# A change to a kernel

A Trainium2 kernel in Tile for eight cores. Each change is traced through the code before it is run; then its result is given, and at the end why.

## The inputs

From the reference program:

~~~python
kernel_name = 'mk_cond_seq_d2_seqx_r4_d7d582'
~~~

The reference program's inputs, by name, type and shape, before any split over the cores:

~~~text
x: bfloat16 [2, 1024, 256]
cond_1024: bfloat16 [2, 256]
L0_cond_W_mod: bfloat16 [256, 1536]
L0_cond_b_mod: bfloat16 [1536]
L0_cond_W_qkv: bfloat16 [256, 3072]
L0_cond_W_out: bfloat16 [1024, 256]
L0_cond_b_out: bfloat16 [256]
L0_cond_W1: bfloat16 [256, 1024]
L0_cond_b1: bfloat16 [1024]
L0_cond_W2: bfloat16 [1024, 256]
L0_cond_b2: bfloat16 [256]
L1_cond_norm_g: bfloat16 [256]
L1_cond_norm_b: bfloat16 [256]
L1_cond_Wq: bfloat16 [256, 256]
L1_cond_bq: bfloat16 [256]
L1_cond_Wk: bfloat16 [256, 256]
L1_cond_bk: bfloat16 [256]
L1_cond_Wv: bfloat16 [256, 256]
L1_cond_bv: bfloat16 [256]
L1_cond_emb_W: bfloat16 [256, 512]
L1_cond_emb_b: bfloat16 [512]
L1_cond_sn_g: bfloat16 [256]
L1_cond_sn_b: bfloat16 [256]
L1_cond_out_W: bfloat16 [256, 256]
L1_cond_out_b: bfloat16 [256]
~~~

## The kernel

This version passes the check below. Parts that the changes do not touch are left out, as marked.

~~~python
from contextlib import ExitStack
from concourse import bass, mybir
from concourse.libnrt import get_dma_mask_from_physical, logical_to_physical_core_id
from concourse.masks import make_identity
BF = mybir.dt.bfloat16
F32 = mybir.dt.float32
ALU = mybir.AluOpType
ACTF = mybir.ActivationFunctionType
AX = mybir.AxisListType
ET = mybir.EngineType
GROUP = [list(range(8))]
EPS = 1e-5
SET_LN_EXP, SET_GELU, SET_SILU = 6, 10, 18
SUM_LO, SUM_HI = 1e-22, 1e22
def input_shard_spec():
    return {"x": ("core_a", None, None), "cond_1024": ("core_a", None)}
def kernel(tc, ins, outs):
    nc = tc.nc
    with ExitStack() as ctx:
        const = ctx.enter_context(tc.sbuf_pool(name="const", bufs=1))
        wk = ctx.enter_context(tc.sbuf_pool(name="wk", bufs=2))
        ctx.enter_context(tc.manual_schedule())
        P = lambda shape, dt, name: const.tile(shape, dt, name=name)
        dma = nc.sync.dma_start
        def load_table(i):
            nc.scalar.add_instruction(mybir.InstLoadActFuncSet(
                name=nc.get_next_instruction_name(), engine=ET.Activation, act_func_set_id=i))
        RB = P([128, 3072], BF, "RB")
# ... lines 29 to 35 left out
        nc.gpsimd.affine_select(out=bm[:], in_=bm[:], compare_op=ALU.is_ge, fill=0.0, base=0,
                                pattern=[[-16, 8]], channel_multiplier=1)
        nc.gpsimd.affine_select(out=bm[:], in_=bm[:], compare_op=ALU.is_ge, fill=0.0, base=15,
                                pattern=[[16, 8]], channel_multiplier=-1)
        nc.gpsimd.memset(RB[:], 0.0)
        xt = P([128, 2, 4, 256], BF, "xt")
        xv = ins["x"][0, :, :].rearrange("(g h p) f -> p h g f", p=128, h=2)
        zero = P([128, 512], BF, "zero")
        nc.vector.memset(zero[:], 0.0)
        bmod = P([128, 1536], BF, "bmod")
        nc.vector.memset(bmod[:], 0.0)
        wmod1 = P([128, 2, 512], BF, "wmod1")
        wmod_v = ins["L0_cond_W_mod"][:, :].rearrange("(c p) n -> p c n", p=128)
        wqkv_v = ins["L0_cond_W_qkv"][:, :].rearrange("(c p) n -> p c n", p=128)
        row = lambda name: ins[name][:].rearrange("(a n) -> a n", a=1)
        nc.scalar.dma_start(out=xt[:, 0, 0:2, :], in_=xv[:, 0, 0:2, :])
        dma(out=xt[:, 0, 2:4, :], in_=xv[:, 0, 2:4, :])
        dma(out=wmod1[:], in_=wmod_v[:, :, 0:512])
        nc.scalar.dma_start(out=bmod[0:1, :], in_=row("L0_cond_b_mod"))
        load_table(SET_LN_EXP)
        dma(out=xt[:, 1, :, :], in_=xv[:, 1, :, :])
        pid = nc.sync.partition_id()
        gidx = pid % 4
        wqkv = P([128, 3, 2, 256], BF, "wqkv")
# ... lines 60 to 64 left out
        def load_bc(key, src):
            bcr[key] = P([128, 256], BF, "bc_" + key)
            dma(out=bcr[key][:], in_=src.to_broadcast([128, 256]))
        load_bc("b_gmsa", row("L0_cond_b_mod")[:, 512:768])
        load_bc("b_gmlp", row("L0_cond_b_mod")[:, 1280:1536])
        wout = P([128, 8, 256], BF, "wout")
        dma(out=wout[:], in_=ins["L0_cond_W_out"][:, :].rearrange("(k p) n -> p k n", p=128))
        load_bc("b_out", row("L0_cond_b_out"))
        xown = P([128, 2, 256], BF, "xown")
        dma(out=xown[:], in_=ins["x"][0, bass.ds(gidx * 256, 256), :].rearrange("(h p) f -> p h f", p=128))
        embw = P([128, 2, 512], BF, "embw")
        dma(out=embw[:], in_=ins["L1_cond_emb_W"][:, :].rearrange("(c p) n -> p c n", p=128))
        rows = {}
        off = 0
        for nm, n in (("L1_cond_emb_b", 512), ("L1_cond_norm_g", 256), ("L1_cond_norm_b", 256),
                      ("L1_cond_sn_g", 256), ("L1_cond_sn_b", 256), ("L0_cond_b1", 1024), ("L1_cond_bq", 256),
                      ("L1_cond_bv", 256)):
            rows[nm] = RB[:, off:off + n]
            dma(out=RB[0:1, off:off + n], in_=row(nm))
            off += n
        w1 = P([128, 2, 1024], BF, "w1")
        dma(out=w1[:], in_=ins["L0_cond_W1"][:, :].rearrange("(c p) n -> p c n", p=128))
        load_bc("b2", row("L0_cond_b2"))
        load_bc("gate", ins["cond_1024"][:, :])
        load_bc("out_b", row("L1_cond_out_b"))
        w2 = P([128, 8, 256], BF, "w2")
        dma(out=w2[:], in_=ins["L0_cond_W2"][:, :].rearrange("(k p) n -> p k n", p=128))
        lw = {}
        for nm in ("Wk", "Wv", "Wq", "out_W"):
            lw[nm] = P([128, 2, 256], BF, "l_" + nm)
            dma(out=lw[nm][:], in_=ins["L1_cond_" + nm][:, :].rearrange("(c p) n -> p c n", p=128))
        wall = P([128, 2, 3072], BF, "wall")
        dma(out=wall[:], in_=wqkv_v)
# ... lines 98 to 103 left out
        par = P([128, 2], F32, "par")
        def f_par():
            nc.vector.tensor_reduce(out=par[:], in_=bm[:].rearrange("p (a i) -> p i a", i=2), axis=AX.X, op=ALU.add)
        vv = P([128, 2, 8, 33], BF, "vv")
# ... lines 108 to 113 left out
        attn = ExitStack()
        ps = attn.enter_context(tc.psum_pool(name="ps", bufs=2))
        S_ = lambda shape=[128, 1024], dt=F32: ps.tile(shape, dt, name="s", tag="s", bufs=2)
        O_ = lambda: ps.tile([128, 2, 512], F32, name="o", tag="o", bufs=1)
        M_ = lambda shape=[128, 512], dt=F32: ps.tile(shape, dt, name="m", tag="m", bufs=2)
        mm = nc.tensor.matmul
        wu = S_()[:, 0:512]
        def warm(n):
            for _ in range(n):
                mm(wu, lhsT=zero[:, 0:128], rhs=zero[:], start=True, stop=True)
        warm(6)
        pid_pe = nc.tensor.partition_id()
        b4_pe = (pid_pe // 4) * 4
        gidx_pe = pid_pe % 4
        def colmm(out, r, off, first):
            mm(out, lhsT=r[:, off:off + 128], rhs=ones128[:, 0:1], start=first, stop=True, skip_group_check=True)
        xn = P([128, 2, 4, 256], BF, "xn")
        xnT = P([128, 2, 1024], BF, "xnT")
# ... lines 132 to 134 left out
        def stats(h, gs):
            st = wk.tile([128, 4, 6], F32, name="st")
            for g in gs:
                nc.vector.bn_stats(out=st[:, g, :], in_=xt[:, h, g, :])
            for g in gs:
                nc.vector.bn_aggr(out=mv[:, h, g, :], in_=st[:, g, :])
        def rstd(h):
            nc.scalar.activation(out=rs[:, h, :], in_=mv[:, h, :, 1], func=ACTF.Ln, bias=epsc[:])
            nc.scalar.activation(out=rs[:, h, :], in_=rs[:, h, :], func=ACTF.Exp, scale=-0.5)
# ... lines 144 to 149 left out
        se = wk.tile([128, 2], F32, name="se")
# ... lines 151 to 156 left out
        def neg_mr(h):
            nc.vector.scalar_tensor_tensor(out=nmr[:, h, :], in0=mv[:, h, :, 0], scalar=-1.0, in1=rs[:, h, :],
                                           op0=ALU.mult, op1=ALU.mult)
        def norm_dve(h, g):
            nc.vector.tensor_scalar(out=xn[:, h, g, :], in0=xt[:, h, g, :], scalar1=mv[:, h, g, 0:1],
                                    scalar2=rs[:, h, g:g + 1], op0=ALU.subtract, op1=ALU.mult)
        def norm_act(h, g):
            nc.scalar.activation(out=xn[:, h, g, :], in_=xt[:, h, g, :], func=ACTF.Identity,
                                 scale=rs[:, h, g:g + 1], bias=nmr[:, h, g:g + 1])
# ... lines 166 to 168 left out
        norm_dve(0, 0)
        nc.vector.tensor_scalar(out=se[:], in0=se[:], scalar1=1.0, scalar2=None, op0=ALU.add)
        norm_dve(0, 1)
        nc.vector.reciprocal(out=se[:], in_=se[:])
# ... lines 173 to 178 left out
        for j in range(4):
            for c in range(2):
                mm(pm[:, j:j + 1], lhsT=wmod1[:, c, j * 128:(j + 1) * 128], rhs=sc_own[:, c:c + 1],
                   start=False, stop=True, skip_group_check=True)
        modc = P([128, 4], F32, "modc")
        nc.vector.tensor_copy(out=modc[:, 0:2], in_=pm[:, 0:2])
        nc.vector.tensor_scalar(out=modc[:, 2:4], in0=pm[:, 2:4], scalar1=1.0, scalar2=None, op0=ALU.add)
        def transp(h, c, t):
            for g in range(4):
                nc.tensor.transpose(t[:, g * 128:(g + 1) * 128], xn[:, h, g, c * 128:(c + 1) * 128], ident[:])
        def modulate(h, c, t, eng):
            o = xnT[:, c, h * 512:(h + 1) * 512]
            if eng == "d":
                nc.vector.tensor_scalar(out=o, in0=t[:, 0:512], scalar1=modc[:, 2 + c:3 + c], scalar2=modc[:, c:c + 1],
                                        op0=ALU.mult, op1=ALU.add)
            else:
                nc.scalar.activation(out=o, in_=t[:, 0:512], func=ACTF.Identity, scale=modc[:, 2 + c:3 + c],
                                     bias=modc[:, c:c + 1])
# ... lines 197 to 200 left out
        def modpart(c, lo, hi, eng):
            o = xnT[:, c, lo:hi]
            if eng == "d":
                nc.vector.tensor_scalar(out=o, in0=tE[c][:, lo:hi], scalar1=modc[:, 2 + c:3 + c],
                                        scalar2=modc[:, c:c + 1], op0=ALU.mult, op1=ALU.add)
            else:
                nc.scalar.activation(out=o, in_=tE[c][:, lo:hi], func=ACTF.Identity, scale=modc[:, 2 + c:3 + c],
                                     bias=modc[:, c:c + 1])
# ... lines 209 to 211 left out
        ve = wk.tile([128, 4], F32, name="ve4")
        nc.vector.tensor_scalar(out=ve[:], in0=mv[:, 1, :, 1], scalar1=EPS, scalar2=None, op0=ALU.add)
        nc.gpsimd.tensor_tensor(out=rs[:, 1, :], in0=ve[:], in1=mhalf[:, 0:1].to_broadcast([128, 4]), op=ALU.pow)
        QT = [P([128, 1024], BF, f"QT{p}") for p in range(2)]
        KT = [P([128, 1024], BF, f"KT{p}") for p in range(2)]
        V = P([128, 8, 4, 65], BF, "V")
        nc.gpsimd.memset(V[:, :, :, 64:65], 1.0)
        steps = {}
        def qk(p, s, h, eng="d", part=None):
            key = ("qk", p, s, h)
            if part != 1:
                steps[key] = M_()
            t = steps[key]
            for c in range(2) if part is None else (part,):
                mm(t[:], lhsT=wqkv[:, s, c, p * 128:(p + 1) * 128], rhs=xnT[:, c, h * 512:(h + 1) * 512],
                   start=(c == 0), stop=(c == 1))
            if part == 0:
                return
            dst = (QT if s == 0 else KT)[p][:, h * 512:(h + 1) * 512]
            if eng == "a":
                nc.scalar.copy(out=dst, in_=t[:])
            else:
                nc.vector.tensor_copy(out=dst, in_=t[:])
        def vtile(t2, part=None):
            if part != 1:
                steps[t2] = M_()
            t = steps[t2]
            for i in range(2) if part is None else (part,):
                for c in range(2):
                    mm(t[:, i * 256:(i + 1) * 256], lhsT=xnT[:, c, (t2 * 2 + i) * 128:(t2 * 2 + i + 1) * 128],
                       rhs=wqkv[:, 2, c, :], start=(c == 0), stop=(c == 1))
            if part == 0:
                return
            nc.vector.tensor_copy(out=V[:, t2 * 2:t2 * 2 + 2, :, 0:64],
                                  in_=t[:].rearrange("p (a h d) -> p a h d", a=2, h=4))
        qk(0, 1, 0, "d")
        qk(0, 0, 0, "a")
        vtile(0)
        for g in range(4):
            norm_dve(1, g)
        units = [(h, p, kt) for p in range(2) for h in range(2) for kt in range(8)]
        NU = len(units)
        st_s, st_p = {}, {}
        acc = {}
        OTr = {}
        def emit_s(u):
            h, p, kt = units[u]
            s = S_()
            for e in range(2):
                r = slice(e * 64, (e + 1) * 64)
                mm(s[:, e * 512:(e + 1) * 512], lhsT=KT[p][r, kt * 128:(kt + 1) * 128],
                   rhs=QT[p][r, h * 512:(h + 1) * 512], start=True, stop=True)
            st_s[u] = s
        def emit_exp(u):
            pe = wk.tile([128, 1024], BF, name="pexp", bufs=5)
            nc.scalar.activation(out=pe[:], in_=st_s.pop(u)[:], func=ACTF.Exp, scale=0.125)
            st_p[u] = pe
        def emit_pv(u):
            h, p, kt = units[u]
            if kt == 0:
                acc[(h, p)] = O_()
            o = acc[(h, p)][:, :, 0:260].rearrange("q e (c d) -> q e c d", c=4)
            for e in range(2):
                for c in range(4):
                    mm(o[:, e, c, :], lhsT=st_p[u][:, e * 512 + c * 128:e * 512 + (c + 1) * 128],
                       rhs=V[:, kt, p * 2 + e, :], start=(kt == 0 and c == 0), stop=(kt == 7), skip_group_check=True)
        rall = P([128, 4, 2, 4], F32, "rall")
        def emit_norm(hp):
            o = acc.pop(hp)[:, :, 0:260].rearrange("q e (c d) -> q e c d", c=4)
            r = rall[:, hp[0] * 2 + hp[1], :, :]
            nc.vector.reciprocal(out=r, in_=o[:, :, :, 64])
            on = wk.tile([128, 4, 2, 64], BF, name="on")
            nc.vector.tensor_tensor(out=on[:].rearrange("q c e d -> q e c d"), in0=o[:, :, :, 0:64],
                                    in1=r.unsqueeze(3).to_broadcast([128, 2, 4, 64]), op=ALU.mult)
            return on
        def emit_send(hp, on, dve=(), guard=None):
            t = M_([128, 4, 128], BF)
            for c in range(4):
                nc.tensor.transpose(t[:, c, :], on[:, c, :, :].rearrange("q e d -> q (e d)"), ident[:])
            for f in dve:
                f()
            ot = ots[hp[0] * 2 + hp[1]]
            nc.vector.tensor_copy(out=ot[:, bass.ds(b4_dve, 4), :], in_=t[:])
            d = P([128, 8, 128], BF, f"OTr{hp[0]}{hp[1]}")
            OTr[hp] = d
            with tc.collective(replica_groups=GROUP, shared_outs=[d[:]] + ([fg[:]] if guard else []),
                               sems=2 if guard else 1) as cc:
                inc = cc.remote_dma_broadcast_einops(d[:], ot[:], remote_sem=cc.sems[0], rearrange="R p S f -> S p R f")
                if guard:
                    guard()
                    inc2 = cc.remote_dma_broadcast_einops(fg[:], fl[:], remote_sem=cc.sems[1], repeat="R p f -> S p R f")
                    cc.wait_inc(cc.sems[1], inc2, acquire=[fg[:]])
                cc.wait_inc(cc.sems[0], inc, acquire=[d[:]])
        def f_odd_tr():
            ts = [M_([128, 512], BF) for _ in range(2)]
            for c in range(2):
                transp(1, c, ts[c])
            for c in range(2):
                modulate(1, c, ts[c], "d")
# ... lines 311 to 315 left out
        def f_cols0(t):
            for j in range(4):
                colmm(t[:, j:j + 1], bmod, 768 + j * 128, j == 0)
                for c in range(2):
                    mm(t[:, j:j + 1], lhsT=wmod2[:, c, 256 + j * 128:384 + j * 128], rhs=sc_own[:, c:c + 1],
                       start=False, stop=True, skip_group_check=True)
        def f_cols0_ev(t):
            nc.vector.tensor_copy(out=cols[:, 8:10], in_=t[:, 0:2])
            nc.vector.tensor_scalar(out=scm[:], in0=t[:, 2:4], scalar1=1.0, scalar2=None, op0=ALU.add)
        def f_cols1(t):
            first = True
            for i, nm in enumerate(("L1_cond_norm_g", "L1_cond_norm_b", "L1_cond_sn_g", "L1_cond_sn_b")):
                for c in range(2):
                    colmm(t[:, i * 2 + c:i * 2 + c + 1], rows[nm], c * 128, first)
                    first = False
            for j in range(4):
                colmm(t[:, 8 + j:9 + j], rows["L1_cond_emb_b"], j * 128, False)
                for c in range(2):
                    mm(t[:, 8 + j:9 + j], lhsT=embw[:, c, j * 128:j * 128 + 128], rhs=sc_own[:, c:c + 1],
                       start=False, stop=True, skip_group_check=True)
        def f_cols1_ev(t):
            nc.vector.tensor_copy(out=cols[:, 0:8], in_=t[:, 0:8])
            nc.vector.tensor_copy(out=cols[:, 12:16], in_=t[:, 8:12])
            s1p = wk.tile([128, 2], F32, name="s1p")
            nc.vector.tensor_scalar(out=s1p[:], in0=cols[:, 12:14], scalar1=1.0, scalar2=None, op0=ALU.add)
            nc.vector.tensor_tensor(out=colA[:], in0=s1p[:], in1=cols[:, 4:6], op=ALU.mult)
            nc.vector.tensor_tensor(out=colB[:], in0=s1p[:], in1=cols[:, 6:8], op=ALU.mult)
            nc.vector.tensor_tensor(out=colB[:], in0=colB[:], in1=cols[:, 14:16], op=ALU.add)
        brows = {k: v[:] for k, v in bcr.items()}
        gmr = P([128, 2, 256], BF, "gmrows")
        def f_scB():
            nc.vector.tensor_copy(out=scB[:], in_=sc_own[:].unsqueeze(2).to_broadcast([128, 2, 128]))
        def f_brow(i):
            off, k = ((0, "gmsa"), (768, "gmlp"))[i]
            t = M_([128, 256])
            for c in range(2):
                mm(t[:], lhsT=scB[:, c, :], rhs=wmod2[:, c, off:off + 256], start=(c == 0), stop=(c == 1))
            nc.vector.tensor_tensor(out=gmr[:, i, :], in0=t[:], in1=brows["b_" + k], op=ALU.add)
            brows[k] = gmr[:, i, :]
        def f_memga():
            for t in ga:
                nc.gpsimd.memset(t[:], 0.0)
# ... lines 358 to 362 left out
        gob = P([128, 256], F32, "gob")
        def f_fold_wout(q):
            sl = slice(q * 4, q * 4 + 4)
            nc.vector.tensor_tensor(out=woutb[:, sl, :], in0=wout[:, sl, :],
                                    in1=brows["gmsa"].unsqueeze(1).to_broadcast([128, 4, 256]), op=ALU.mult)
        def f_fold_w2(q):
            sl = slice(q * 4, q * 4 + 4)
            nc.vector.tensor_tensor(out=w2b[:, sl, :], in0=w2[:, sl, :],
                                    in1=brows["gmlp"].unsqueeze(1).to_broadcast([128, 4, 256]), op=ALU.mult)
        def f_resA():
            tmp = wk.tile([128, 256], F32, name="gbo")
            nc.gpsimd.tensor_tensor(out=tmp[:], in0=brows["gmsa"], in1=brows["b_out"], op=ALU.mult)
            nc.gpsimd.tensor_tensor(out=res0[:], in0=xown[:], in1=tmp[:].unsqueeze(1).to_broadcast([128, 2, 256]),
                                    op=ALU.add)
        def f_resB():
            nc.gpsimd.tensor_tensor(out=gb2[:], in0=brows["gmlp"], in1=brows["b2"], op=ALU.mult)
            nc.gpsimd.tensor_tensor(out=gob[:], in0=brows["gate"], in1=brows["out_b"], op=ALU.mult)
        def f_fold_ow():
            nc.gpsimd.tensor_tensor(out=owb[:], in0=lw["out_W"][:],
                                    in1=brows["gate"].unsqueeze(1).to_broadcast([128, 2, 256]), op=ALU.mult)
# ... lines 383 to 389 left out
        def outproj(h, t, ps_=(0, 1)):
            for p in ps_:
                for g in range(4):
                    mm(t[:, 0:256], lhsT=OTr[(h, p)][:, bass.ds(b4_pe + g, 1), :].rearrange("p a j -> p (a j)"),
                       rhs=woutb[:, g * 2 + p, :], start=(p == 0 and g == 0), stop=(p == 1 and g == 3))
        def ln_stats(key, srcs, eng="a", mid=lambda: None):
            n = len(srcs)
            st = wk.tile([128, n, 6], F32, name="lst", bufs=4)
            if key not in lnv:
                lnv[key] = P([128, n, 2], F32, "lmv" + key), P([128, n], F32, "lrs" + key)
            m, r = lnv[key]
# ... lines 401 to 405 left out
            if eng == "p":
                ve = wk.tile([128, n], F32, name="lve", bufs=4)
                nc.vector.tensor_scalar(out=ve[:], in0=m[:, :, 1], scalar1=EPS, scalar2=None, op0=ALU.add)
                nc.gpsimd.tensor_tensor(out=r[:], in0=ve[:], in1=mhalf[:, 0:n], op=ALU.pow)
        def ln_rstd(key):
            m, r = lnv[key]
            nc.scalar.activation(out=r[:], in_=m[:, :, 1], func=ACTF.Ln, bias=epsc[:])
            nc.scalar.activation(out=r[:], in_=r[:], func=ACTF.Exp, scale=-0.5)
        def ln_apply(key, src, i=0):
            m, r = lnv[key]
            o = wk.tile([128, 256], BF, name="lno", bufs=4)
            nc.vector.tensor_scalar(out=o[:], in0=src, scalar1=m[:, i, 0:1], scalar2=r[:, i:i + 1], op0=ALU.subtract,
                                    op1=ALU.mult)
            return o
        def transpose2(o, t):
            for c in range(2):
                nc.tensor.transpose(t[:, c, :], o[:, c * 128:(c + 1) * 128], ident[:])
        def evac2(dst, t, sc, sh):
            for c in range(2):
                nc.vector.tensor_scalar(out=dst[:, c, :], in0=t[:, c, :], scalar1=sc[:, c:c + 1],
                                        scalar2=sh[:, c:c + 1], op0=ALU.mult, op1=ALU.add)
        def ff1_bias(t, half):
            for i in range(4):
                k = half * 4 + i
                mm(t[:, i * 128:(i + 1) * 128], lhsT=rows["L0_cond_b1"][:, k * 128:(k + 1) * 128], rhs=ones128[:],
                   start=(i == 0), stop=False, skip_group_check=True)
        def ff1(t, half, h, cs=(0, 1)):
            for i in range(4):
                k = half * 4 + i
                for c in cs:
                    mm(t[:, i * 128:(i + 1) * 128], lhsT=w1[:, c, k * 128:(k + 1) * 128], rhs=hT[:, h, c, :],
                       start=False, stop=(c == 1), skip_group_check=True)
        fl = P([128, 1], F32, "fl")
        fg = P([128, 8, 1], F32, "fg")
        slowi = P([128, 1], mybir.dt.int32, "slowi")
        gt = {}
        def g_local():
            c = wk.tile([128, 32], F32, name="gc")
            ra = rall[:].rearrange("q i e c -> q (i e c)")
            nc.vector.tensor_scalar(out=c[:], in0=ra, scalar1=1.0 / SUM_HI, scalar2=1.0 / SUM_LO, op0=ALU.max, op1=ALU.min)
            nc.vector.tensor_tensor(out=c[:], in0=c[:], in1=ra, op=ALU.is_equal)
            nc.vector.tensor_reduce(out=fl[:], in_=c[:], axis=AX.X, op=ALU.add)
        gct = P([128, 1], BF, "gct")
        def g_red():
            nc.vector.tensor_reduce(out=gct[:], in_=fg[:, :, 0], axis=AX.X, op=ALU.min)
        def g_flag(t):
            mm(t, lhsT=ones128[:], rhs=gct[:], start=True, stop=True)
        def g_int(t):
            nc.vector.tensor_scalar(out=slowi[:], in0=t, scalar1=32.0 * 128 - 0.5, scalar2=None, op0=ALU.is_lt)
        def g_load():
            gt["rv"] = nc.values_load(slowi[0:1, 0:1], engines=(ET.PE, ET.Activation, ET.DVE, ET.Pool, ET.SP), min_val=0,
                                      max_val=1, skip_runtime_bounds_check_because="written as 0 or 1 by a comparison")
        t0 = {}
        def f_t0_op(p):
            if p == 0:
                t0["po"] = M_([128, 256])
            outproj(0, t0["po"], (p,))
            if p == 1:
                nc.vector.tensor_tensor(out=x1[:, 0, :], in0=t0["po"][:], in1=res0[:, 0, :], op=ALU.add)
                ln_stats("l2_0", [x1[:, 0, :]], "p")
        def f_t0_apply():
            t0["o"] = ln_apply("l2_0", x1[:, 0, :])
        fill = {u: [] for u in range(NU + 1)}
        post = {u: [] for u in range(NU + 1)}
        fill[0] = [f_odd_tr]
        fill[1] = [lambda: qk(0, 1, 1), lambda: vtile(1)]
        fill[3] = [lambda: vtile(2, 0)]
        fill[4] = [lambda: vtile(2, 1), lambda: qk(0, 0, 1, "d", 0)]
        fill[5] = [lambda: qk(0, 0, 1, "d", 1), lambda: vtile(3, 0)]
        fill[6] = [lambda: vtile(3, 1), f_par]
        fill[7] = [f_scB]
        fill[9] = [lambda: qk(1, 1, 0)]
        fill[11] = [lambda: qk(1, 0, 0, "d", 0)]
        fill[12] = [lambda: qk(1, 0, 0, "d", 1)]
        fill[13] = [lambda: qk(1, 1, 1, "d", 0), f_memga]
        fill[14] = [lambda: qk(1, 1, 1, "d", 1)]
        fill[17] = [lambda: qk(1, 0, 1)]
        fill[19] = [lambda: f_brow(0)]
        fill[20] = [f_resA, lambda: f_fold_wout(0)]
        fill[21] = [lambda: f_fold_wout(1)]
        fill[22] = [lambda: f_brow(1)]
        fill[23] = [lambda: f_fold_w2(0), f_resB]
        fill[26] = [lambda: f_fold_w2(1)]
        fill[27] = [lambda: f_t0_op(0)]
        fill[29] = [lambda: f_t0_op(1)]
        pv_at = {1: [], 2: [0], 3: [1, 2], 9: [], 10: [8, 9], 17: [], 18: [16, 17], 25: [], 26: [24, 25]}
        emit_s(0)
        pend = None
        for u in range(NU + 1):
            if u + 1 < NU:
                emit_s(u + 1)
            if u < NU:
                emit_exp(u)
            new = None
            pre = u == 1 or (u % 8 == 1 and u > 1)
            if pre:
                for f in fill[u]:
                    f()
            for v in pv_at.get(u, [u - 1] if u else []):
                h, p, kt = units[v]
                emit_pv(v)
                if kt == 7:
                    new = ((h, p), emit_norm((h, p)))
            if pend is not None and u % 8 == 1:
                emit_send(*pend)
                pend = None
            if new is not None:
                pend = new
            for f in fill[u] if not pre else ():
                f()
        load_table(SET_GELU)
        colt0 = S_()
        pf0 = S_()
        def warma(n, t):
            for _ in range(n):
                mm(t[:, 0:512], lhsT=zero[:, 0:128], rhs=zero[:], start=True, stop=True)
        f_cols0(colt0)
        warma(1, pf0)
        t0t = ps.tile([128, 2, 128], BF, name="o", tag="o", bufs=1)
        emit_send(*pend, dve=[f_t0_apply], guard=lambda: (f_cols0_ev(colt0), g_local()))
        transpose2(t0["o"], t0t)
        for c in range(2):
            nc.scalar.activation(out=hT[:, 0, c, :], in_=t0t[:, c, :], func=ACTF.Identity, scale=scm[:, c:c + 1],
                                 bias=cols[:, 8 + c:9 + c])
        colt = M_()
        f_cols1(colt)
        f_cols1_ev(colt)
        for half in range(2):
            ff1_bias(pf0[:, half * 512:(half + 1) * 512], half)
        warma(2, colt0)
        for half in range(2):
            ff1(pf0[:, half * 512:(half + 1) * 512], half, 0)
        nc.scalar.activation(out=gT[:, 0, :, :].rearrange("p a b -> p (a b)"), in_=pf0[:], func=ACTF.Gelu)
        nc.gpsimd.tensor_tensor(out=res1[:, 0, :], in0=x1[:, 0, :], in1=gb2[:], op=ALU.add)
        f_fold_ow()
        def ff2(h, t, ks=range(8)):
            for k in ks:
                mm(t[:], lhsT=gT[:, h, k, :], rhs=w2b[:, k, :], start=(k == 0), stop=(k == 7))
        xT2 = P([128, 2, 2, 128], BF, "xT2")
        ek = P([128, 2, 256], BF, "ek")
# ... lines 546 to 548 left out
        gx = P([128, 8, 2, 36], F32, "gx")
        def l3_tr(h, t=None):
            o = ln_apply(f"l3_{h}", x2[:, h, :])
            t = t or T_([128, 2, 128], BF)
            transpose2(o, t)
            return t
        def l3_ev(h, t):
            evac2(xT2[:, h, :, :], t, cols[:, 0:2], cols[:, 2:4])
        def k_mm(h):
            pk = T_([128, 2, 128])
            for c in range(2):
                for o in range(2):
                    mm(pk[:, o, :], lhsT=lw["Wk"][:, c, o * 128:(o + 1) * 128], rhs=xT2[:, h, c, :],
                       start=(c == 0 and o == 0), stop=(c == 1), skip_group_check=True)
            return pk
        def k_max(h, pk, mid=lambda: None):
            nm = wk.tile([128, 2], BF, name="nm")
            nc.vector.tensor_reduce(out=nm[:], in_=pk[:], axis=AX.X, op=ALU.max, negate=True)
            mid()
            dg = wk.tile([128, 2, 128], BF, name="dg")
            nc.vector.tensor_tensor(out=dg[:], in0=ident[:].unsqueeze(1).to_broadcast([128, 2, 128]),
                                    in1=nm[:].unsqueeze(2).to_broadcast([128, 2, 128]), op=ALU.mult)
            nc.vector.tensor_copy(out=cx[:, h, :, 17], in_=nm[:])
            return dg
        def kv_mm(h):
            pkt, pvt = T_([128, 256]), T_([128, 256])
            for c in range(2):
                mm(pkt[:], lhsT=xT2[:, h, c, :], rhs=lw["Wk"][:, c, :], start=(c == 0), stop=False,
                   skip_group_check=True)
            for c in range(2):
                mm(pvt[:], lhsT=xT2[:, h, c, :], rhs=lw["Wv"][:, c, :], start=(c == 0), stop=(c == 1))
            return pkt, pvt
        def k_shift(pkt, dg):
            for o in range(2):
                mm(pkt[:, o * 128:(o + 1) * 128], lhsT=ones128[:], rhs=dg[:, o, :], start=False, stop=(o == 1),
                   skip_group_check=True)
        def v_copy(h, t):
            nc.scalar.copy(out=vv[:, h, :, 0:32], in_=t[:].rearrange("p (a n) -> p a n", a=8))
        def ctx_mm(h):
            t = T_([128, 2, 33])
            for o in range(2):
                for j in range(4):
                    mm(t[j * 32:(j + 1) * 32, o, :], lhsT=ek[:, h, o * 128 + j * 32:o * 128 + (j + 1) * 32],
                       rhs=vv[:, h, o * 4 + j, :], start=(o == 0), stop=True, skip_group_check=True)
            return t
        def ctx_pack(h, t):
            tmp = wk.tile([128, 2, 16], F32, name="cxm")
            nc.vector.tensor_scalar(out=tmp[:], in0=t[:, :, 16:32], scalar1=par[:, 1:2], scalar2=None, op0=ALU.mult)
            nc.vector.tensor_copy(out=cx[:, h, :, 16:17], in_=t[:, :, 32:33])
            nc.vector.scalar_tensor_tensor(out=cx[:, h, :, 0:16], in0=t[:, :, 0:16], scalar=par[:, 0:1], in1=tmp[:],
                                           op0=ALU.mult, op1=ALU.add)
        def ctx_send(h):
            with tc.collective(replica_groups=GROUP, shared_outs=[gx[:, :, h, :]], sems=1) as cc:
                inc = cc.remote_dma_broadcast_einops(gx[:, :, h, :], cx[:, h, :, :].rearrange("p o n -> p (o n)"),
                                                     remote_sem=cc.sems[0], repeat="R p f -> S p R f")
                cc.wait_inc(cc.sems[0], inc, acquire=[gx[:, :, h, :]])
        def q_mm(h):
            t = T_([128, 256])
            mm(t[:], lhsT=ones128[:], rhs=rows["L1_cond_bq"], start=True, stop=False)
            for c in range(2):
                mm(t[:], lhsT=xT2[:, h, c, :], rhs=lw["Wq"][:, c, :], start=False, stop=(c == 1))
            return t
        bc16 = lambda t: t[:].unsqueeze(2).to_broadcast([128, 16, 16])
        def q_sub(t):
            qm = wk.tile([128, 16], F32, name="qm")
            qs = wk.tile([128, 256], F32, name="qs")
            v3 = t[:].rearrange("p (h d) -> p h d", h=16)
            nc.vector.tensor_reduce(out=qm[:], in_=v3, axis=AX.X, op=ALU.max)
            nc.vector.tensor_tensor(out=qs[:].rearrange("p (h d) -> p h d", h=16), in0=v3, in1=bc16(qm), op=ALU.subtract)
            return qs
        def q_fin(h, qs, eng):
            qd = wk.tile([128, 16], F32, name="qd")
            s3 = qs[:].rearrange("p (h d) -> p h d", h=16)
            nc.vector.tensor_reduce(out=qd[:], in_=s3, axis=AX.X, op=ALU.add)
            nc.vector.reciprocal(out=qd[:], in_=qd[:])
            eng.tensor_tensor(out=qn[:, h, :].rearrange("p (h d) -> p h d", h=16), in0=s3, in1=bc16(qd), op=ALU.mult)
        def q_tr(h):
            t = T_([128, 2, 128], BF)
            transpose2(qn[:, h, :], t)
            nc.scalar.copy(out=qT[:, h, :, :], in_=t[:])
        def safe_attention():
            load_table(SET_LN_EXP)
            res = P([128, 2, 8, 128], BF, "slow")
            with tc.For_i(0, 8, 1) as hp:
# ... lines 633 to 637 left out
                q2 = wk.tile([128, 2, 128], BF, name="q2", bufs=1)
                nc.vector.tensor_copy(out=q2[:], in_=tq[:])
                k2 = wk.tile([128, 1024], BF, name="k2", bufs=1)
                v2 = wk.tile([128, 8, 128], BF, name="v2", bufs=1)
                for n in range(2):
                    tk = S_()[:, 0:512]
                    for c in range(2):
                        mm(tk, lhsT=wall[:, c, bass.ds(hp * 128 + 1024, 128)],
                           rhs=xnT[:, c, n * 512:(n + 1) * 512], start=(c == 0), stop=(c == 1))
                    nc.vector.tensor_copy(out=k2[:, n * 512:(n + 1) * 512], in_=tk)
                    tv = S_()[:, 0:512].rearrange("q (a b) -> q a b", a=4)
                    for i in range(4):
                        for c in range(2):
                            mm(tv[:, i, :], lhsT=xnT[:, c, (n * 4 + i) * 128:(n * 4 + i + 1) * 128],
                               rhs=wall[:, c, bass.ds(hp * 128 + 2048, 128)], start=(c == 0), stop=(c == 1))
                    nc.vector.tensor_copy(out=v2[:, n * 4:n * 4 + 4, :], in_=tv)
                with tc.For_i(0, 2, 1) as h:
                    q3 = wk.tile([128, 128], BF, name="q3", bufs=1)
                    nc.vector.tensor_copy(out=q3[:], in_=q2[:, bass.ds(h, 1), :].rearrange("q a b -> q (a b)"))
                    on2 = wk.tile([128, 128], BF, name="on2", bufs=1)
                    for e in range(2):
                        r = slice(e * 64, (e + 1) * 64)
                        nm = wk.tile([128, 6], F32, name="snm")
                        s_ = S_()
                        s2 = [s_[:, n * 512:(n + 1) * 512] for n in range(2)]
                        for n in range(2):
                            mm(s2[n], lhsT=q3[r, :],
                               rhs=k2[r, n * 512:(n + 1) * 512], start=True, stop=True)
                            nc.vector.tensor_reduce(out=nm[:, n:n + 1], in_=s2[n], axis=AX.X, op=ALU.max)
                        nc.vector.tensor_scalar(out=nm[:, 2:3], in0=nm[:, 0:1], scalar1=nm[:, 1:2], scalar2=-0.125,
                                                op0=ALU.max, op1=ALU.mult)
                        pr = wk.tile([128, 1024], BF, name="pexp", bufs=5)
                        for n in range(2):
                            nc.scalar.activation(out=pr[:, n * 512:(n + 1) * 512], in_=s2[n], func=ACTF.Exp, scale=0.125,
                                                 bias=nm[:, 2:3], accum_out=nm[:, 3 + n:4 + n])
                        tt = S_([128, 8, 128], BF)
                        for n in range(8):
                            nc.tensor.transpose(tt[:, n, :], pr[:, n * 128:(n + 1) * 128], ident[:])
                        pT = wk.tile([128, 8, 128], BF, name="pT2", bufs=1)
                        nc.vector.tensor_copy(out=pT[:], in_=tt[:])
                        to = S_([128, 64])
                        for n in range(8):
                            mm(to[:], lhsT=pT[:, n, :], rhs=v2[:, n, r], start=(n == 0), stop=(n == 7))
                        nc.vector.tensor_tensor(out=nm[:, 5:6], in0=nm[:, 3:4], in1=nm[:, 4:5], op=ALU.add)
                        nc.vector.reciprocal(out=nm[:, 5:6], in_=nm[:, 5:6])
                        nc.vector.tensor_scalar(out=on2[:, r], in0=to[:], scalar1=nm[:, 5:6], scalar2=None, op0=ALU.mult)
                    to = S_([128, 128], BF)
                    nc.tensor.transpose(to[:], on2[:], ident[:])
                    nc.vector.tensor_copy(out=res[:, bass.ds(h, 1), bass.ds(hp, 1), :].rearrange("q a b c -> q (a b c)"),
                                          in_=to[:])
            with tc.For_i(0, 2, 1) as h:
                one = lambda t: t[:, bass.ds(h, 1), :].rearrange("q a b -> q (a b)")
                po = S_([128, 256])
                for k in range(8):
                    mm(po[:], lhsT=res[:, bass.ds(h, 1), k, :].rearrange("q a b -> q (a b)"), rhs=woutb[:, k, :],
                       start=(k == 0), stop=(k == 7))
                nc.vector.tensor_tensor(out=one(x1), in0=po[:], in1=one(res0), op=ALU.add)
                nc.gpsimd.tensor_tensor(out=one(res1), in0=one(x1), in1=gb2[:], op=ALU.add)
                ln_stats("s2", [one(x1)], "p")
                o = ln_apply("s2", one(x1))
                t = S_([128, 2, 128], BF)
                transpose2(o, t)
# ... lines 700 to 703 left out
            with tc.For_i(0, 8, 1) as k:
                t = S_([128, 2, 128])
                mm(t[:], lhsT=rows["L0_cond_b1"][:, bass.ds(k * 128, 128)], rhs=ones128[:].unsqueeze(1).to_broadcast([128, 2, 128]),
                   start=True, stop=False)
                for c in range(2):
                    mm(t[:], lhsT=w1[:, c, bass.ds(k * 128, 128)], rhs=hT[:, :, c, :], start=False, stop=(c == 1))
# ... lines 710 to 713 left out
        pfo = O_()
        pf = [pfo[:, half, :] for half in range(2)]
        outproj(1, po1, (0,))
        for _ in range(2):
            mm(pf[0], lhsT=zero[:, 0:128], rhs=zero[:], start=True, stop=True)
        outproj(1, po1, (1,))
        py0, tfl = M_([128, 256]), M_([128, 1])
# ... lines 721 to 725 left out
        ln_stats("l2_1", [x1[:, 1, :]], "p", mid=lambda: g_int(tfl[:]))
        for half in range(2):
            ff1_bias(pf[half], half)
        g_load()
        with tc.If(gt["rv"] > 0, preferred_fallthrough_block=False):
# ... lines 731 to 734 left out
        def warm3(n):
            for _ in range(n):
                mm(wt[:, 0:512], lhsT=zero[:, 0:128], rhs=zero[:], start=True, stop=True)
        transpose2(o, t21)
        warm3(2)
# ... lines 740 to 744 left out
        for c in range(2):
            for half in range(2):
                ff1(pf[half], half, 1, (c,))
        for half in range(2):
            nc.scalar.activation(out=gT[:, 1, half * 4:half * 4 + 4, :].rearrange("p a b -> p (a b)"), in_=pf[half],
                                 func=ACTF.Gelu)
        o30 = ln_apply("l3_0", x2[:, 0, :])
        attn.close()
        tp = ctx.enter_context(tc.psum_pool(name="tp", bufs=1, reuse_waits="tile"))
        T_ = lambda shape=[128, 512], dt=F32: tp.tile(shape, dt, name="t", tag="t", bufs=7)
        wt = tp.tile([128, 512], F32, name="wt", tag="wt", bufs=1)
        def warm2(n):
            for _ in range(n):
                mm(wt[:], lhsT=zero[:, 0:128], rhs=zero[:], start=True, stop=True)
        load_table(SET_LN_EXP)
        py1 = T_([128, 256])
        t30b = T_([128, 2, 128], BF)
        ff2(1, py1, range(0, 4))
        transpose2(o30, t30b)
        l3_ev(0, t30b)
        ff2(1, py1, range(4, 8))
        nc.vector.tensor_tensor(out=x2[:, 1, :], in0=py1[:], in1=res1[:, 1, :], op=ALU.add)
        ln_stats("l3_1", [x2[:, 1, :]])
        ln_rstd("l3_1")
        nc.gpsimd.tensor_tensor(out=res2[:, 1, :], in0=x2[:, 1, :], in1=gob[:], op=ALU.add)
        pk0 = k_mm(0)
        pkt0, pvt0 = kv_mm(0)
        pq0 = q_mm(0)
        t31 = [T_([128, 128], BF) for _ in range(2)]
        def l3_1():
            o = ln_apply("l3_1", x2[:, 1, :])
            for c in range(2):
                nc.tensor.transpose(t31[c][:], o[:, c * 128:(c + 1) * 128], ident[:])
        dg0 = k_max(0, pk0, l3_1)
        nc.vector.tensor_scalar(out=xT2[:, 1, 0, :], in0=t31[0][:], scalar1=cols[:, 0:1], scalar2=cols[:, 2:3],
                                op0=ALU.mult, op1=ALU.add)
        nc.scalar.activation(out=xT2[:, 1, 1, :], in_=t31[1][:], func=ACTF.Identity, scale=cols[:, 1:2], bias=cols[:, 3:4])
        k_shift(pkt0, dg0)
        v_copy(0, pvt0)
        nc.scalar.activation(out=ek[:, 0, :], in_=pkt0[:], func=ACTF.Exp)
        cp0 = ctx_mm(0)
        pk1 = k_mm(1)
        pkt1, pvt1 = kv_mm(1)
        dg1 = k_max(1, pk1)
        v_copy(1, pvt1)
        k_shift(pkt1, dg1)
        qs0 = q_sub(pq0)
        nc.scalar.activation(out=ek[:, 1, :], in_=pkt1[:], func=ACTF.Exp)
        nc.scalar.activation(out=qs0[:], in_=qs0[:], func=ACTF.Exp)
        ctx_pack(0, cp0)
        ctx_send(0)
        pq1 = q_mm(1)
        cp1 = ctx_mm(1)
        ctx_pack(1, cp1)
        ctx_send(1)
        qs1 = q_sub(pq1)
        nc.scalar.activation(out=qs1[:], in_=qs1[:], func=ACTF.Exp)
        q_fin(0, qs0, nc.gpsimd)
        q_fin(1, qs1, nc.vector)
        warm2(5)
        pyy = [T_([128, 256]) for _ in range(2)]
        for h in range(2):
            mm(pyy[h][:], lhsT=ones128[:], rhs=rows["L1_cond_bv"], start=True, stop=False, skip_group_check=True)
        g8 = gx[:, bass.ds(b4_dve, 4), :, :].rearrange("p r t (o n) -> p (r t) o n", o=2)
        gm = wk.tile([128, 2], F32, name="gm")
        nc.vector.tensor_reduce(out=gm[:], in_=g8[:, :, :, 17].rearrange("p r o -> p o r"), axis=AX.X, op=ALU.min)
        wr = wk.tile([128, 8, 2], F32, name="wr")
        nc.vector.tensor_tensor(out=wr[:], in0=gm[:].unsqueeze(1).to_broadcast([128, 8, 2]), in1=g8[:, :, :, 17],
                                op=ALU.subtract)
        nc.scalar.activation(out=wr[:], in_=wr[:], func=ACTF.Exp)
        q_tr(0)
        q_tr(1)
        load_table(SET_SILU)
        warm2(4)
        wx = wk.tile([128, 2, 17, 8], F32, name="wx")
        nc.vector.tensor_tensor(out=wx[:].rearrange("p o n r -> p r o n"), in0=g8[:, :, :, 0:17],
                                in1=wr[:].unsqueeze(3).to_broadcast([128, 8, 2, 17]), op=ALU.mult)
        cs = wk.tile([128, 2, 17], F32, name="cs")
        nc.vector.tensor_reduce(out=cs[:], in_=wx[:], axis=AX.X, op=ALU.add)
        rc = wk.tile([128, 2], F32, name="rc")
        nc.vector.reciprocal(out=rc[:], in_=cs[:, :, 16])
        BD = P([128, 2, 8, 16], BF, "BD")
# ... lines 827 to 830 left out
        for o in range(2):
            for h in range(2):
                mm(pyy[h][:, o * 128:(o + 1) * 128], lhsT=qT[:, h, o, :], rhs=BD[:, o, :, :].rearrange("p h l -> p (h l)"),
                   start=False, stop=(o == 1), skip_group_check=True)
        tY = [T_([128, 2, 128], BF) for _ in range(2)]
        for h in range(2):
# ... lines 837 to 870 left out
        for h in range(2):
            (nc.scalar if h else nc.sync).dma_start(out=outv[h], in_=ga[h][:])
~~~

## The check

Each version is built for the chip and then run in the instruction-level simulator with its race detector on. The run must end, and the outputs must be finite and agree with the reference within bounds. A version can fail by a data race, a semaphore race, a deadlock, NaN or inf, wrong values, a read of memory that it has not written, or a refusal by the build. The simulator fills memory that was never written with NaN and refuses most reads of bytes that still belong to an earlier tile. Tile gives a tile its slot at its first write; tiles of one tag take their slots in the order in which the code first writes them, while other ready work may be reordered; a deadlock over slots is found when the kernel is built. The race detector takes semaphore waits and drains, with what follows from them, as order. Queue order serves between TensorE's matmuls and transposes, except in the row-tile case below; on another engine it does not order a compute instruction's write after an earlier compute instruction's read, whatever the distance. It also counts as data races, when nothing orders them, two engines on one PSUM bank and 32-partition quadrant, reads included; two matmuls from different row tiles of one tiling mode into one bank and quadrant; and two Pool instructions in which different Q7 cores both read or both write the same 16 partitions, the cores being counted from each operand's start partition. A wait on an engine's compute instruction covers its earlier compute instructions. Most reads of SBUF or PSUM bytes last written under another tensor's name are refused, padding included.

## Change 1, to the kernel above

~~~diff
--- before.py
+++ after.py
@@ -271,10 +271,13 @@
             if kt == 0:
                 acc[(h, p)] = O_()
             o = acc[(h, p)][:, :, 0:260].rearrange("q e (c d) -> q e c d", c=4)
-            for e in range(2):
+            for n in range(2):
                 for c in range(4):
-                    mm(o[:, e, c, :], lhsT=st_p[u][:, e * 512 + c * 128:e * 512 + (c + 1) * 128],
-                       rhs=V[:, kt, p * 2 + e, :], start=(kt == 0 and c == 0), stop=(kt == 7), skip_group_check=True)
+                    for half in range(2):
+                        e, r = n ^ half, slice(half * 64, (half + 1) * 64)
+                        mm(o[:, e, c, :], lhsT=st_p[u][r, e * 512 + c * 128:e * 512 + (c + 1) * 128],
+                           rhs=V[r, kt, p * 2 + e, :], start=(kt == 0 and c == 0 and n == 0), stop=(kt == 7),
+                           skip_group_check=True)
         rall = P([128, 4, 2, 4], F32, "rall")
         def emit_norm(hp):
             o = acc.pop(hp)[:, :, 0:260].rearrange("q e (c d) -> q e c d", c=4)
@@ -782,9 +785,9 @@
         k_shift(pkt0, dg0)
         v_copy(0, pvt0)
         nc.scalar.activation(out=ek[:, 0, :], in_=pkt0[:], func=ACTF.Exp)
-        cp0 = ctx_mm(0)
         pk1 = k_mm(1)
         pkt1, pvt1 = kv_mm(1)
+        cp0 = ctx_mm(0)
         dg1 = k_max(1, pk1)
         v_copy(1, pvt1)
         k_shift(pkt1, dg1)
~~~

### Trace

1. Hunk by hunk.
 - Hunk 1 (`emit_pv`): each K=128 PV matmul becomes two K=64 matmuls, on partitions 0-63 and 64-127 of `st_p[u]` and `V`. It writes the two banks of the tag "o" tile, with `e = n ^ half`, and `start` now also needs `n == 0`.
 - Hunk 2: `cp0 = ctx_mm(0)` moves after `k_mm(1)` and `kv_mm(1)`. It touches tag "t" (7 one-bank slots), `ek[:, 0]` and `vv[:, 0]`.

2. Hunk 1, operand legality. `r` is `slice(0, 64)` or `slice(64, 128)`. `st_p[u][r, e*512+c*128 : ...+128]` is [64, 128], and `V[r, kt, p*2+e, :]` is [64, 65]. Both operands start at the same partition, 0 or 64. The output `o[:, e, c, :]` is 128 partitions by 65 columns, inside one bank: with c=3 it ends at column 260 of 512. `pexp` is written whole by `emit_exp`; `V` is written by `vtile`, plus the ones column by memset. Legal, and no new name is read.

3. Does every product still occur once? For fixed c, n=0 gives (half 0, e=0) and (half 1, e=1); n=1 gives (half 0, e=1) and (half 1, e=0). Each e receives both halves, so the sum over 128 rows is complete.

4. Are the start flags right? At kt=0, c=0, n=0, half 0 starts bank 0 and half 1 starts bank 1. Each is the first matmul in its bank, clearing that bank's bits on all four quadrants. The c=1..3 matmuls then find clear bits and overwrite, and n=1 finds them set and adds. At kt=7 nothing restarts. In issue order the arithmetic is right.

5. Is that order guaranteed? The K=64 operands place half 0 in the row tile at 0 and half 1 in the row tile at 64, both in the same tiling mode. The sequence for one unit is:
 - n=0, c=0: row 0 to bank 0, row 64 to bank 1; the same for c=1, 2, 3.
 - n=1, c=0: row 0 to bank 1, row 64 to bank 0; the same for c=1, 2, 3.

 Adjacent matmuls within one n use different banks, which is evidently what `n ^ half` is for. At the turn the banks swap: the last of n=0 (c=3, half 1) is row tile 64 into bank 1, and the next instruction (n=1, c=0, half 0) is row tile 0 into bank 1. All quadrants 0-3 are shared, since M=128.

6. What could order that pair? The loop body holds only `mm` calls, with no other engine's instruction between, so no cross-engine wait falls there. The operands of the second were ready already: the same `st_p[u]` and `V` tiles that n=0 used. The Trainium skill's PSUM page states that different row tiles may not access one bank at the same time and that software must synchronise them; on silicon this raises the collision error or gives silently wrong sums. Between two TensorE instructions Tile relies on queue order, which does not serve across row tiles of one tiling mode that write one bank and quadrant. No semaphore is taken from the o-tile dependence.

7. Further pairs: n=0, c=0, half 0 (row 0, bank 0) against n=1, c=0, half 1 (row 64, bank 0) even writes the same 65 columns, also without a wait. This recurs in all 32 units; unit 0 is the first, through `pv_at[2] = [0]`. For contrast, `emit_s` pairs rows 0-63 with bank 0 and rows 64-127 with bank 1 in every trip, so its row tiles never swap banks.

8. Hunk 2, slots. Tag "t" first writes now run py1, t30b, pk0, pkt0, pvt0, pq0, t31[0], t31[1], pk1, pkt1, pvt1, cp0, pq1. By cp0 five releases are needed, and these are enough: py1 (read by the `x2[:, 1]` add), t30b (`l3_ev(0)`), pk0 (`k_max(0)`), pkt0 (the Exp into `ek[:, 0]`) and pvt0 (`v_copy(0)`). Each release stands earlier in the code, so no cycle forms.

9. Hunk 2, data. `ctx_mm(0)` reads `ek[:, 0]` and `vv[:, 0]`, written by the Exp and `v_copy(0)` above it. `cp0` is first read in `ctx_pack(0, cp0)`, still later. Its column tiles use all 128 rows and its own bank, while pkt1's open group lies in another. This hunk is clean.

10. Weighing: hunk 2 closes, and the sums of hunk 1 are right in issue order. The fault is steps 5-7, present on every schedule from the first PV unit and ahead of any output comparison. The forecast is a data race: matmuls of two row tiles on one PSUM bank and quadrant with nothing ordering them.

Verdict before the run: it fails with a data race (chance of passing: 4 in 100).

### Result

The version failed with a data race.

~~~text
concourse.bass_interp.WorkerRaceCondition: Worker process crashed during simulation: 1 (exit code 1), 2 (exit code 1), 3 (exit code 1), 4 (exit code 1), 5 (exit code 1), 6 (exit code 1), 7 (exit code 1), 8 (exit code 1)
Worker 1 raised bass_rust.PsumBankConflict: PSUM bank conflict (core 0): PE WRITE(o_374) and the earlier PE WRITE(o_374) both use PSUM bank 5, partitions 0-31, and nothing orders them: the earlier instruction is PE instruction #140 and engine PE is only synchronized with PE instructions through #104. PSUM collision: two Tensor Engine matmuls from different row tiles (stationary operands at SBUF partitions 64 and 0, tiling mode 64x128) write the same PSUM bank quadrant (partitions 0-127 and 0-127) without ordering. The PE array runs different row tiles of one tiling mode concurrently; on trn2 t [cut]
Prior Instruction I-382 :  PE Matmult out=[dt.float32@o_374_set+707:[[1024, 128], [1, 65]]] in=[dt.bfloat16@V_292_set+133185:[[2080, 64], [1, 65]], dt.bfloat16@pexp_340_set+66432:[[1024, 64], [1, 128]]] start_tensor_calc=False stop_tensor_calc=False tile_size=(64, 128) tile_position=(64, 0) ldweights=False  layer=timed_kernel
Current Instruction I-383 :  PE Matmult out=[dt.float32@o_374_set+512:[[1024, 128], [1, 65]]] in=[dt.bfloat16@V_292_set+65:[[2080, 64], [1, 65]], dt.bfloat16@pexp_340_set+512:[[1024, 64], [1, 128]]] start_tensor_calc=False stop_tensor_calc=False tile_size=(64, 128) tile_position=(0, 0) ldweights=False  layer=timed_kernel
Prior Instruction Traceback:
File "kernel.py", line 509, in kernel
emit_pv(v)
File "kernel.py", line 278, in emit_pv
mm(o[:, e, c, :], lhsT=st_p[u][r, e * 512 + c * 128:e * 512 + (c + 1) * 128],
~~~

## Trying a fix

Steps 5 and 6 found this: #140 (I-382, stationary at partition 64) and I-383 (partition 0) both write o_374, bank 5; PE is synchronised only through #104. With this bank mapping a repair needs a wait or an explicit drain at each turn of `n` and between units, since the banks swap there too.

~~~diff
--- before.py
+++ after.py
@@ -254,4 +254,5 @@
         st_s, st_p = {}, {}
         acc = {}
+        pvd = P([128, 2, 4], F32, "pvd")
         OTr = {}
         def emit_s(u):
@@ -277,6 +278,7 @@
                         e, r = n ^ half, slice(half * 64, (half + 1) * 64)
                         mm(o[:, e, c, :], lhsT=st_p[u][r, e * 512 + c * 128:e * 512 + (c + 1) * 128],
-                           rhs=V[r, kt, p * 2 + e, :], start=(kt == 0 and c == 0 and n == 0), stop=(kt == 7),
+                           rhs=V[r, kt, p * 2 + e, :], start=(kt == 0 and c == 0 and n == 0), stop=True,
                            skip_group_check=True)
+                nc.vector.tensor_copy(out=pvd[:], in_=o[:, :, :, 64])
         rall = P([128, 4, 2, 4], F32, "rall")
         def emit_norm(hp):
~~~

The copy reads a column of all eight blocks, so VectorE waits for the last matmuls of both row tiles, and the next ones wait for the copy. Every swap is then ordered; at `kt == 7` the next tile waits for `emit_norm`. `start` alone clears bits, so with `stop=True` no partial sum is lost. New risks are a refused read amid accumulation and 64 extra waits; every wait points back in code order, so no cycle should form. Chance of passing: 82 in 100.

The patched version passed the check.

The pass confirms that the copy after each pass over `c` orders the swaps; the patched version was not run on a chip. It cures the fault and keeps the row tiles, but TensorE now waits for VectorE at each turn. Nothing reads `pvd`: the copy is there only for the waits that it brings. The copy after the last pass at `kt == 7` is redundant beside `emit_norm`, and alternating the bank mapping by unit could spare the waits between units. Neither `stop=True` nor the moved `cp0` was tested alone.

## Why change 1 failed

The deciding rule stands in the check's text and in the Trainium skill's PSUM page: queue order does not serve across row tiles of one tiling mode that write one PSUM bank and quadrant, and software must synchronise them. Before the change each PV matmul spanned all 128 rows, so one bank never changed row tile and queue order was enough. A chip would likely be harmed: the skill measures error 1004 for such writes at 4 or more fp32 columns, and these have 65. Not run there.

The trace in hindsight. The forecast was right. Steps 5 and 6 decided it, and both hold: the pair at the turn of `n` is the one reported, and no semaphore came from the o-tile dependence. The recount agrees: four blocks of 65 end at column 260, there are 32 units, and cp0 is the twelfth first write of tag "t". Step 7 leaves out one further swap, between n=1 of a unit and n=0 of the next on the same "o" tile; from one such tile to the next, `emit_norm` orders it. The patched version keeps the moved `cp0` and passed, so the run agrees with steps 8 and 9.

To carry over. When a full-height matmul is split into row tiles, list (row tile, bank, quadrants) in issue order, including the turns between loops and between units. Wherever a bank and quadrant changes row tile within one tiling mode, look for a semaphore wait or a drain that orders the two writes, directly or through another engine, because queue order does not serve there.
